# A change to a kernel

A Trainium2 kernel in raw Bass. Each change is traced through the code before it is run; then its result is given, and at the end why.

## The inputs

From the reference program:

~~~python
kernel_name = 'mk_lm_tower_d2_tok_ids1024_r4_20c446'
~~~

The reference program's inputs, by name, type and shape:

~~~text
x: int32 [16, 128]
L0_tok_weight: float32 [50257, 256]
L0_attn_Wqkv: float32 [768, 256]
L0_attn_bqkv: float32 [768]
L0_attn_Wout: float32 [256, 256]
L0_attn_bout: float32 [256]
L0_attn_gamma: float32 [256]
L0_attn_beta: float32 [256]
L0_ffn_CB: float32 [256, 256]
L0_ffn_SCB: float32 [256]
L0_ffn_bias: float32 [256]
L1_attn_Wq: float32 [256, 256]
L1_attn_bq: float32 [256]
L1_attn_Wk: float32 [256, 256]
L1_attn_bk: float32 [256]
L1_attn_Wv: float32 [256, 256]
L1_attn_bv: float32 [256]
L1_attn_Wo: float32 [256, 256]
L1_attn_bo: float32 [256]
L1_attn_proj: float32 [64, 16]
L1_attn_W1: float32 [1024, 256]
L1_attn_b1: float32 [1024]
L1_attn_W2: float32 [256, 1024]
L1_attn_b2: float32 [256]
L1_attn_g2: float32 [256]
L1_attn_be2: float32 [256]
L1_attn_g3: float32 [256]
L1_attn_be3: float32 [256]
L1_ffn_router_w: float32 [8, 256]
L1_ffn_expert_gate: float32 [8, 256, 512]
L1_ffn_expert_up: float32 [8, 256, 512]
L1_ffn_expert_down: float32 [8, 512, 256]
L1_ffn_shared_gate: float32 [256, 512]
L1_ffn_shared_up: float32 [256, 512]
L1_ffn_shared_down: float32 [512, 256]
~~~

## The kernel

This version passes the check below. Parts that the changes do not touch are left out, as marked.

~~~python
from contextlib import ExitStack
import concourse.bass as bass
from concourse import mybir
ALU = mybir.AluOpType
ACT = mybir.ActivationFunctionType
AX = mybir.AxisListType
F32 = mybir.dt.float32
F16 = mybir.dt.float16
F32R = mybir.dt.float32r
U32 = mybir.dt.uint32
I32 = mybir.dt.int32
MAX = bass.bass_isa.ReduceOp.max
P = 128
MOE_SLOTS = 2
# ... lines 15 to 22 stand in the diff
ROWS = ["v0_bias", "out0_bias", "gamma0", "beta0", "ffn0_scb", "ffn0_bias",
        "v1_bias", "out1_bias", "g2", "be2", "b2", "g3", "be3"]
def bass_lm_tower(nc, idx, table, w_qk0, w_v0, w_out0, cb, w_qk1, w_v1, w_out1, proj, w_ff1, w_ff2,
                  w_router, w_shared_gate, w_shared_up, w_shared_down, w_experts, rows, cols, ident, causal,
                  head_sum, before, out):
    D = table.shape[1]
    T = idx.shape[1]
    KD = D // P
    HEADS, DH = 16, D // 16
    PAIRS = HEADS // 2
    M = proj.shape[1]
    FF1 = w_ff1.shape[2]
    KF = FF1 // P
    F = w_shared_gate.shape[2]
    KE = F // P
    E = w_router.shape[2]
    V1 = DH + 1
# ... lines 40 to 47 left out
    with ExitStack() as ctx:
        def sb(name, shape, dt=F32):
            return ctx.enter_context(nc.sbuf_tensor(name, shape, dt))
        def sem(name):
            return ctx.enter_context(nc.semaphore(name))
# ... lines 53 to 58 left out
        id_sb = sb("id_sb", [P, P])
# ... lines 60 to 63 left out
        ln_eps = sb("ln_eps", [P, 1])
        cols_sb = sb("cols_sb", [P, cols.shape[1]])
        spare = [RESIDENT * EXPERT, E * EXPERT]
        def overlaid(k, n):
            at = spare[0]
# ... lines 69 to 84 left out
        row = {n: rows_sb[:, i, :] for i, n in enumerate(ROWS)}
        at = [0]
        def columns(n):
            at[0] += n
            return cols_sb[:, at[0] - n:at[0]]
# ... lines 90 to 94 left out
        partition = columns(1)
        yA, tmpA, preA = sb("yA", [P, D]), sb("tmpA", [P, D]), sb("preA", [P, D])
        yTA = sb("yTA", [P, KD, P])
# ... lines 98 to 104 stand in the diff
        qkB = sb("qkB", [P, 4, P])
# ... lines 106 to 116 stand in the diff
        gC = sb("gC", [P, F])
        tC = sb("tC", [P, F])
        hT = sb("hT", [P, KE, P])
# ... lines 120 to 127 stand in the diff
        top = sb("top", [P, 4])
        psA = ctx.enter_context(nc.psum_tensor("psA", [P, 3, 512], F32))
        psB = ctx.enter_context(nc.psum_tensor("psB", [P, 3, 512], F32))
        psC = ctx.enter_context(nc.psum_tensor("psC", [P, 2, 512], F32))
# ... lines 132 to 141 left out
        flatS = S_sb[:].rearrange("p b a n -> p (b a n)")
        tile_expert = sb("tile_expert", [P, SORTED_TILES], I32)[:]
        tile_row = sb("tile_row", [P, SORTED_TILES], I32)[:]
        sorted_dram = nc.dram_tensor("sorted_rows", [(E * SPAN + 1) * P, ROW], F32, kind="Internal").ap()
        names = """idx_loaded small_loaded vectors_loaded zero_ready consts_ready gathered_rest
# ... lines 147 to 157 stand in the diff
        pad_tile_stored table_ready xT_psum xT_ready eg_psum eu_psum
        tanh_eg eh_ready ehT_psum ehT_ready ey_psum ey_ready eg_ready
        table_step prepared unused""".split()
# ... lines 161 to 168 stand in the diff
        x_loaded = [sem(f"x_loaded{s}") for s in range(MOE_SLOTS)]
        home_loaded = [sem(f"home_loaded{s}") for s in range(MOE_SLOTS)]
        home_stored = [sem(f"home_stored{s}") for s in range(MOE_SLOTS)]
        xm = [yA[:], yB[:]]
        xT = [yTA[:], yTB[:]]
        eg1 = [kf[:].rearrange("p h m -> p (h m)")[:, 0:F], qf[:].rearrange("p h m -> p (h m)")[:, 0:F]]
        eg2 = [kf[:].rearrange("p h m -> p (h m)")[:, F:2 * F], qf[:].rearrange("p h m -> p (h m)")[:, F:2 * F]]
        eh = [xA[:], sqB[:]]
        ehT = [qkA[:], qkB[:]]
        ey = [tmpA[:], tmpB[:]]
        banks_of = [[psA[:, 0, :], psA[:, 1, :], psA[:, 2, :], psC[:, 0, :]],
                    [psB[:, 0, :], psB[:, 1, :], psB[:, 2, :], psC[:, 1, :]]]
        def flat(v):
# ... lines 182 to 189 stand in the diff
            return v.unsqueeze(2).broadcast_to([P, HEADS, n])
        def run_steps(engine, order):
            def step(u, active):
                for p, stage in order:
                    if p in active:
                        stage(u - p)
# ... lines 196 to 206 left out
        def _(sp):
            sp.dma_start(idx_sb[:], idx).then_inc(S["idx_loaded"], 16)
            for dst, src in ((id_sb[:], ident), (cols_sb[:], cols)):
                sp.dma_start(dst, src).then_inc(S["small_loaded"], 16)
            for dst, src in ((qk0_sb, w_qk0), (v0_sb, w_v0)):
                sp.dma_start(dst, src).then_inc(S["qkv0_loaded"], 16)
# ... lines 213 to 217 left out
            for h in range(8):
                sp.dma_start(proj_sb[DH * h:DH * h + DH, M * h:M * h + M], proj).then_inc(S["proj_loaded"], 16)
            for dst, src in ((cb_sb, cb), (qk1_sb, w_qk1), (v1w_sb, w_v1), (hsum_sb[:], head_sum), (out1_sb, w_out1)):
                sp.dma_start(dst, src).then_inc(S["middle_loaded"], 16)
            for dst, src in ((ff1_sb, w_ff1), (ff2_sb, w_ff2), (router_sb[:], w_router), (sg_sb, w_shared_gate),
                             (su_sb, w_shared_up), (sd_sb, w_shared_down), (before_sb[:], before)):
                sp.dma_start(dst, src).then_inc(S["last_loaded"], 16)
            sp.wait_ge(S["pads_ready"], 2)
            sp.dma_start(sorted_dram[E * SPAN * P:, :], pads[:]).then_inc(S["pad_tile_stored"], 16)
            def load_experts(first, last, done):
                for e in range(first, last):
                    sp.dma_start(we[:, e * EXPERT:(e + 1) * EXPERT], w_experts[e]).then_inc(S[done], 16)
# ... lines 230 to 274 left out
        def _(pool):
            pool.memset(pow_half[:], -0.5).then_inc(S["zero_ready"], 1)
            pool.memset(ln_eps[:], LN_EPS).then_inc(S["zero_ready"], 1)
            pool.memset(proj_sb[:], 0.0).then_inc(S["zero_ready"], 1)
# ... lines 279 to 286 stand in the diff
                pool.indirect_dma_start(out=H[:, t, :], out_offset=None, in_=table,
                                        in_offset=bass.IndirectOffsetOnAxis(ap=idx_sb[:, t:t + 1], axis=0)
                                        ).then_inc(done, 16)
# ... lines 290 to 294 left out
            for t in range(GATHERED_ALONE):
                gather(t, gathered[t])
            pool.wait_ge(S["zero_ready"], 3)
# ... lines 298 to 305 stand in the diff
            def ahead_A(t):
                if isinstance(t, int):
                    pool.wait_ge(S["vectors_loaded"], 16)
# ... lines 309 to 312 left out
                pool.tensor_tensor(preA[:], H[:, t, :], row["beta0"], ALU.add).then_inc(S["preA_ready"], 1)
            def ahead_A2(t):
                pool.tensor_tensor(preA[:], H[:, t, :], row["ffn0_bias"], ALU.add).then_inc(S["preA2_ready"], 1)
            def ahead_B(t):
                pool.wait_ge(src_ready[3], t + 1)
                pool.tensor_tensor(preB[:], yB[:], row["out1_bias"], ALU.add).then_inc(S["preB_ready"], 1)
# ... lines 319 to 322 left out
            def ahead_C(t):
                pool.wait_ge(S["x1_ready"], t + 1)
                pool.tensor_tensor(preC[:], x1[:], row["b2"], ALU.add).then_inc(S["preC_ready"], 1)
                pool.tensor_tensor(H[:, t, :], H[:, t, :], row["be3"], ALU.add).then_inc(S["hC_ahead"], 1)
            def scatter(t):
                pool.wait_ge(S["slot_ready"], t * 2 + 2)
                pool.wait_ge(S["tile_done"], t + 1)
                pool.sem_inc(S["unused"], 1)
# ... lines 331 to 337 stand in the diff
                (A, inverse_deviation(1)), (A, inverse_deviation(2)), (A, ahead_A2), (B, inverse_deviation(4)),
                (C, scatter),
# ... lines 340 to 358 left out
        def _(act):
            def operand(k, dst, src):
                def stage(t):
                    act.wait_ge(srcT_psum[k], t + 1)
                    act.activation(flat(dst[:]), src[:, 0:D], ACT.Copy).then_inc(srcT_ready[k], 1)
                return stage
            def round_before(t):
                if isinstance(t, int) and t == 0:
                    act.wait_ge(S["last_loaded"], 16 * 7)
                    act.activation(before16[:], before_sb[:], ACT.Copy).then_inc(S["before_ready"], 1)
            def exp_min(t):
                act.wait_ge(S["xmin_ready"], t + 1)
                act.activation(qz[:].rearrange("p a b n -> p (a b n)"), qz[:].rearrange("p a b n -> p (a b n)"),
                               ACT.Exp).then_inc(S["exp_ready"], 1)
            def square(t):
                act.wait_ge(S["qk1_ready"], t + 1)
                act.activation(flat(sqB[:]), flat(qkB[:]), ACT.Square).then_inc(S["square_ready"], 1)
            def high_qk(t):
                act.wait_ge(S["qk1_ready"], t + 1)
                act.activation(flat(qkR[:, 0]), flat(qkB[:]), ACT.Copy).then_inc(S["qk_high"], 1)
            def high_proj(t):
                if isinstance(t, int) and t == 0:
                    act.wait_ge(S["proj_scaled"], 1)
                    act.activation(projR[:, 0], proj_sb[:], ACT.Copy).then_inc(S["proj_high"], 1)
            def read_xk(t):
                act.wait_ge(S["xk_psum"], t + 1)
                act.activation(flat(kf[:]), psB[:, 1:3, :].rearrange("p b n -> p (b n)"), ACT.Copy
                               ).then_inc(S["xk_read"], 1)
            def exp_q(t):
                act.wait_ge(S["qexp_in"], t + 1)
                act.activation(flat(qf[:]), flat(qf[:]), ACT.Exp).then_inc(S["qfeat_ready"], 1)
            def exp_k(t):
                act.wait_ge(S["kexp_in"], t + 1)
                act.activation(flat(kf[:]), flat(kf[:]), ACT.Exp).then_inc(S["kexp_out"], 1)
            def read_qT(t):
# ... lines 394 to 399 stand in the diff
                    for f in range(4 * half, 4 * half + 4):
                        act.activation(ffT[:, f, :], psC[:, 1 - half, f % 4 * P:f % 4 * P + P], ACT.Relu,
                                       bias=b1_col[:, f:f + 1]).then_inc(S["ff_ready"], 1)
                return stage
            def tanh_top(t):
                act.wait_ge(S["logit_read"], t + 1)
                act.activation(top[:, 1:2], top[:, 0:1], ACT.Tanh, scale=0.5).then_inc(S["tanh_top"], 1)
            def tanh_gate(t):
                act.wait_ge(S["gate_psum"], t + 1)
                act.activation(tC[:], psC[:, 0, :], ACT.Tanh, scale=0.5).then_inc(S["tanh_gate"], 1)
            act.wait_ge(S["small_loaded"], 16 * 2)
# ... lines 411 to 419 stand in the diff
                    act.wait_ge(S["xT_psum"], j + 1)
                    act.activation(flat(xT[s]), banks_of[s][0][:, 0:D], ACT.Copy).then_inc(S["xT_ready"], 1)
            def expert_tiles(i, following):
# ... lines 423 to 427 left out
                for s, j in tiles_of(i):
                    act.wait_ge(S["ehT_psum"], j + 1)
                    act.activation(flat(ehT[s]), banks_of[s][3], ACT.Copy).then_inc(S["ehT_ready"], 1)
# ... lines 431 to 436 left out
        def _(dve):
            links = [0, 0, 0]
            def link(p, t, ins):
                links[p] += 1
                ins.then_inc(dve_step[p], 1)
                dve.wait_ge(dve_step[p], t * LINKS[p] + links[p])
            def begins(p):
                assert links[p] in (0, LINKS[p]), (p, links)
                links[p] = 0
            def norm_stats(k, p, src, t):
                dve.sem_inc(S["unused"], 1)
                link(p, t, dve.bn_stats(stats[:, k], src))
                dve.sem_inc(S["unused"], 1)
                dve.bn_aggr(mv[:, k], stats[:, k]).then_inc(var_ready[k], 1)
# ... lines 451 to 465 stand in the diff
                    dve.wait_ge(gathered[t], 16)
                else:
                    dve.wait_ge(S["gathered_rest"], 16 * (T - GATHERED_ALONE))
                norm_stats(0, 0, H[:, t, :], t)
            def a_norm(t):
                normalise(yA[:], H[:, t, :], 0, t).then_inc(src_ready[0], 1)
            def a_qkv(t):
                dve.wait_ge(S["qk0_psum"], t + 1)
                link(0, t, dve.tensor_tensor(xA[:], by4(psA[:, 1, :]), chunk_bias(qk0_bias, 4), ALU.add))
# ... lines 475 to 481 stand in the diff
                                                    in1=qz[:].rearrange("p a b n -> p (a b) n"),
                                                    op0=ALU.max, op1=ALU.add))
                for a in range(2):
                    link(0, t, dve.tensor_scalar(qz[:, :, a, :], qkA[:, 0:KD, :], FEAT_EPS, parity[:, a:a + 1],
                                                 ALU.add, ALU.mult))
                dve.tensor_scalar(qkA[:, KD:4, :], qkA[:, KD:4, :], FEAT_EPS, None,
                                  ALU.add).then_inc(S["qk0_ready"], 1)
            def a_mask(t):
                for b in range(4):
                    dve.wait_ge(S["scores_psum"], t * 4 + (b + 1))
# ... lines 492 to 500 stand in the diff
                norm_stats(1, 0, tmpA[:], t)
            def a_residual(t):
                link(0, t, normalise(tmpA[:], tmpA[:], 1, t))
                link(0, t, dve.tensor_tensor(tmpA[:], tmpA[:], row["gamma0"], ALU.mult))
                dve.wait_ge(S["preA_ready"], t + 1)
                link(0, t, dve.tensor_tensor(H[:, t, :], tmpA[:], preA[:], ALU.add))
                norm_stats(2, 0, H[:, t, :], t)
            def a_norm2(t):
                normalise(yA[:], H[:, t, :], 2, t).then_inc(src_ready[2], 1)
            def a_ffn(t):
# ... lines 511 to 513 left out
                link(0, t, dve.tensor_tensor(H[:, t, :], tmpA[:], preA[:], ALU.add))
# ... lines 515 to 517 left out
            def b_norm(t):
                normalise(yB[:], H[:, t, :], 3, t).then_inc(src_ready[3], 1)
            def b_qkv(t):
                dve.wait_ge(S["qk1_psum"], t + 1)
# ... lines 522 to 528 stand in the diff
                                  ).then_inc(S["qk_split"], 1)
            def b_kmax(t):
                dve.wait_ge(S["diag_psum"], t + 1)
                dve.tensor_copy(flat(diag[:]), psB[:, 0, 0:2 * HEADS]).then_inc(S["diag_read"], 1)
                dve.wait_ge(S["xk_read"], t + 1)
                dve.tensor_reduce(kmax[:, 0, :], kf[:], AX.X, ALU.max).then_inc(S["kmax_ready"], 1)
            def b_q(t):
                xq = psB[:, 0:2, :].rearrange("p b (h m) -> p (b h) m", m=M)
                dve.wait_ge(S["xq_psum"], t + 1)
                link(1, t, dve.tensor_reduce(qmax[:, 0, :], xq, AX.X, ALU.max))
                link(1, t, dve.tensor_tensor(qmax[:, 1, :], qmax[:, 0, :], diag[:, 0, :], ALU.add))
                dve.tensor_tensor(qf[:], xq, by_head(qmax[:, 1, :], M), ALU.subtract).then_inc(S["qexp_in"], 1)
            def b_k(t):
                dve.wait_ge(S["kmax_all"], t + 1)
                link(1, t, dve.tensor_tensor(kmax[:, 2, :], kmax[:, 1, :], diag[:, 1, :], ALU.add))
                dve.tensor_tensor(kf[:], kf[:], by_head(kmax[:, 2, :], M), ALU.subtract).then_inc(S["kexp_in"], 1)
            def b_keps(t):
                dve.wait_ge(S["kexp_out"], t + 1)
# ... lines 547 to 559 stand in the diff
                link(1, t, dve.tensor_tensor(tmpB[:], psB[:, 1, 0:D], preB[:], ALU.add))
                norm_stats(4, 1, tmpB[:], t)
            def b_x(t):
                link(1, t, normalise(tmpB[:], tmpB[:], 4, t))
                link(1, t, dve.tensor_tensor(tmpB[:], tmpB[:], row["g2"], ALU.mult))
                dve.tensor_tensor(x1[:], tmpB[:], row["be2"], ALU.add).then_inc(S["x1_ready"], 1)
# ... lines 566 to 571 left out
            def c_residual(t):
# ... lines 573 to 577 left out
            def c_norm(t):
                normalise(yC[:], H[:, t, :], 6, t).then_inc(src_ready[6], 1)
            def c_logits(t):
# ... lines 581 to 584 left out
            def c_choose(t):
# ... lines 586 to 589 left out
            def c_slot(t):
# ... lines 591 to 599 left out
            def c_hidden(t):
                dve.wait_ge(S["tanh_top"], t + 1)
# ... lines 602 to 604 left out
                dve.wait_ge(S["tanh_gate"], t + 1)
                link(2, t, dve.scalar_tensor_tensor(out=gC[:], in0=tC[:], scalar=1.0, in1=psC[:, 0, :],
                                                    op0=ALU.add, op1=ALU.mult))
                dve.wait_ge(S["up_psum"], t + 1)
                dve.scalar_tensor_tensor(out=flat(hT[:]), in0=gC[:], scalar=0.5, in1=psC[:, 1, :],
                                         op0=ALU.mult, op1=ALU.mult).then_inc(S["hT_ready"], 1)
            def c_down(t):
                dve.wait_ge(S["down_psum"], t + 1)
                link(2, t, dve.tensor_tensor(send[:, D:2 * D], psC[:, 0, 0:D], H[:, t, :], ALU.add))
                dve.sem_inc(S["tile_done"], 1)
            def prepare(t):
# ... lines 616 to 622 stand in the diff
                    dve.wait_ge(S["prepared"], 3)
            def prepare_proj(t):
                if isinstance(t, int) and t == 0:
                    dve.wait_ge(S["proj_loaded"], 16 * 8)
                    dve.tensor_scalar(proj_sb[:], proj_sb[:], float(DH) ** -0.25, None,
                                      ALU.mult).then_inc(S["proj_scaled"], 1)
            def low_proj(t):
                if isinstance(t, int) and t == 0:
                    dve.wait_ge(S["proj_high"], 1)
                    dve.tensor_tensor(projR[:, 1], proj_sb[:], projR[:, 0].bitcast(F32), ALU.subtract
                                      ).then_inc(S["proj_split"], 1)
            dve.wait_ge(S["small_loaded"], 16 * 2)
# ... lines 635 to 643 stand in the diff
                steps[0] += 1
                ins.then_inc(S["table_step"], 1)
                dve.wait_ge(S["table_step"], steps[0])
            first_tile, need, behind = rt[:, 0:E], rt[:, E:2 * E], [rt[:, 2 * E:3 * E], rt[:, 3 * E:4 * E]]
            count, shift = rt[:, 4 * E:5 * E], rt[:, 5 * E:6 * E]
# ... lines 649 to 661 left out
            src, d = need, 1
            while d < E:
                dst = behind[0] if src is not behind[0] else behind[1]
                then(dve.tensor_copy(dst[:, 0:d], src[:, 0:d]))
                then(dve.tensor_tensor(dst[:, d:E], src[:, d:E], src[:, 0:E - d], ALU.add))
                src, d = dst, 2 * d
# ... lines 668 to 683 left out
            def expert_tiles(i):
                for s, j in tiles_of(i):
                    dve.wait_ge(S["tanh_eg"], j + 1)
                    dve.scalar_tensor_tensor(out=eg2[s], in0=eg1[s], scalar=1.0, in1=banks_of[s][1],
                                             op0=ALU.add, op1=ALU.mult).then_inc(S["eg_ready"], 1)
                    dve.wait_ge(S["eg_ready"], j + 1)
                    dve.wait_ge(S["eu_psum"], j + 1)
                    dve.scalar_tensor_tensor(out=flat(eh[s]), in0=eg2[s], scalar=0.5, in1=banks_of[s][2],
                                             op0=ALU.mult, op1=ALU.mult).then_inc(S["eh_ready"], 1)
# ... lines 693 to 701 left out
        def _(pe):
            def matmul(o, a, b, start, stop):
                return pe.matmul(o, a, b, start=start, stop=stop)
            def transposed(k, dst, src):
                def stage(t):
                    pe.wait_ge(S["x1_ready"] if k == 5 else src_ready[k], t + 1)
                    if k == 5:
                        pe.wait_ge(S["tile_done"], t)
                    for c in range(KD):
                        ins = pe.transpose(dst[:, c * P:(c + 1) * P], src[:, c * P:(c + 1) * P], id_sb[:])
                    ins.then_inc(srcT_psum[k], 1)
                return stage
            def by_token(o, a, b, chunks):
                for c in range(chunks):
                    ins = matmul(o, a[:, c, :], b[:, c, :], c == 0, c == chunks - 1)
                return ins
            def by_channel(bank, yT, w, blocks):
                for n, m in enumerate(blocks):
                    for c in range(KD):
                        ins = matmul(bank[:, n * P:(n + 1) * P], w[:, c, m * P:(m + 1) * P], yT[:, c, :],
                                     c == 0, c == KD - 1)
                return ins
            def a_qkv(t):
                pe.wait_ge(srcT_ready[0], t + 1)
                by_channel(psA[:, 1, :], yTA, qk0_sb, range(4)).then_inc(S["qk0_psum"], 1)
                by_token(psA[:, 2, 0:D], yTA, v0_sb, KD).then_inc(S["v0_psum"], 1)
            def a_scores(b):
# ... lines 729 to 735 stand in the diff
                    for half in range(2):
                        ins = matmul(psA[:, b % 3, half * 256:half * 256 + 256], qkA[rows_of, KD + half, :],
# ... lines 738 to 753 stand in the diff
            def a_ffn(t):
                pe.wait_ge(srcT_ready[2], t + 1)
                by_token(psA[:, 1, 0:D], yTA, cb_sb, KD).then_inc(S["ffn0_psum"], 1)
            def b_qkv(t):
                pe.wait_ge(srcT_ready[3], t + 1)
                by_channel(psB[:, 1, :], yTB, qk1_sb, range(4)).then_inc(S["qk1_psum"], 1)
                by_token(psB[:, 2, 0:D], yTB, v1w_sb, KD).then_inc(S["v1_psum"], 1)
            def features(bank, chunk):
                for n, (x, w) in enumerate(((0, 0), (0, 1), (1, 0))):
                    ins = matmul(bank, qkR[:, x, chunk, :], projR[:, w], n == 0, n == 2)
                return ins
            def b_diag(t):
                pe.wait_ge(S["square_ready"], t + 1)
                for c in range(4):
                    ins = matmul(psB[:, 0, 8 * c:8 * c + 8], sqB[:, c, :], hsum_sb[:], True, True)
                ins.then_inc(S["diag_psum"], 1)
            def b_k(t):
                pe.wait_ge(S["v1_ready"], t + 1)
                pe.wait_ge(S["qk_split"], t + 1)
                for c in range(KD):
                    ins = features(psB[:, 1 + c, :], KD + c)
                ins.then_inc(S["xk_psum"], 1)
            def b_q(t):
                pe.wait_ge(S["diag_read"], t + 1)
                pe.wait_ge(S["xk_read"], t + 1)
                for c in range(KD):
                    ins = features(psB[:, c, :], c)
                ins.then_inc(S["xq_psum"], 1)
            def b_qT(t):
                pe.wait_ge(S["qfeat_ready"], t + 1)
                for pair in range(PAIRS):
                    ins = pe.transpose(psB[:, pair // 4, pair % 4 * P:pair % 4 * P + P],
                                       flat(qf[:])[:, pair * P:(pair + 1) * P], id_sb[:])
                ins.then_inc(S["qT_psum"], 1)
            def b_ctx(quarter):
                def stage(t):
# ... lines 790 to 810 stand in the diff
            def c_ff1(half):
                def stage(t):
                    pe.wait_ge(srcT_ready[5], t + 1)
                    by_channel(psC[:, 1 - half, :], yTC, ff1_sb, range(4 * half, 4 * half + 4)
                               ).then_inc(S["ff1_psum"], 1)
                return stage
            def c_ff2(half):
                def stage(t):
                    pe.wait_ge(S["ff_ready"], t * KF + KF)
                    for c in range(KF // 2 * half, KF // 2 * (half + 1)):
                        ins = matmul(psC[:, 1, 0:D], ffT[:, c, :], ff2_sb[:, c, :], c == 0, c == KF - 1)
                    ins.then_inc(S["ff2_psum"], 1)
                return stage
            def c_gate(t):
                pe.wait_ge(srcT_ready[6], t + 1)
                by_token(psC[:, 1, 0:E], yTC, router_sb, KD).then_inc(S["logit_psum"], 1)
                by_channel(psC[:, 0, :], yTC, sg_sb, range(KE)).then_inc(S["gate_psum"], 1)
            def c_up(t):
                pe.wait_ge(S["logit_read"], t + 1)
                by_channel(psC[:, 1, :], yTC, su_sb, range(KE)).then_inc(S["up_psum"], 1)
            def c_count(t):
# ... lines 832 to 834 left out
                matmul(psC[:, 1, E:2 * E], ones_sb[:], onehot[:], True, True).then_inc(S["count_psum"], 1)
            def c_down(t):
                pe.wait_ge(S["hT_ready"], t + 1)
                by_token(psC[:, 0, 0:D], hT, sd_sb, KE).then_inc(S["down_psum"], 1)
            def once(stage, name, value):
                def first(t):
                    if not isinstance(t, int) or t == 0:
                        pe.wait_ge(S[name], value)
                    stage(t)
                return first
            pe.wait_ge(S["small_loaded"], 16 * 2)
            run_steps(pe, [
                (C, transposed(5, psC[:, 0, :], x1)), (C, once(c_ff1(0), "last_loaded", 16 * 7)),
# ... lines 848 to 859 stand in the diff
            pe.wait_ge(S["experts_loaded"], 16 * RESIDENT)
            pe.wait_ge(S["late_loaded"], 16 * (E - RESIDENT))
            def transpose_x(i):
                for s, _ in tiles_of(i):
                    pe.wait_ge(x_loaded[s], i * 16 + 16)
                    for c in range(KD):
                        ins = pe.transpose(banks_of[s][0][:, c * P:(c + 1) * P], xm[s][:, c * P:(c + 1) * P], id_sb[:])
                    ins.then_inc(S["xT_psum"], 1)
            def expert_tiles(i, following):
                expert = [pe.value_load(tile_expert[0:1, bass.ds(j, 1)], min_val=0, max_val=E - 1)
                          for _, j in tiles_of(i)]
                for s, j in tiles_of(i):
                    pe.wait_ge(S["xT_ready"], j + 1)
                    for b, at, done in ((1, GATE, "eg_psum"), (2, UP, "eu_psum")):
                        for c in range(KD):
                            ins = matmul(banks_of[s][b], xT[s][:, c, :],
                                         we[:, bass.ds(expert[s] * EXPERT + (at + c * F), F)], c == 0, c == KD - 1)
                        ins.then_inc(S[done], 1)
                for k in following:
                    transpose_x(k)
                for s, j in tiles_of(i):
                    pe.wait_ge(S["eh_ready"], j + 1)
                    for c in range(KE):
                        ins = pe.transpose(banks_of[s][3][:, c * P:(c + 1) * P], eh[s][:, c, :], id_sb[:])
                    ins.then_inc(S["ehT_psum"], 1)
                for s, j in tiles_of(i):
                    pe.wait_ge(S["ehT_ready"], j + 1)
                    for c in range(KE):
                        ins = matmul(banks_of[s][3][:, 0:D], ehT[s][:, c, :],
                                     we[:, bass.ds(expert[s] * EXPERT + (DOWN + c * D), D)], c == 0, c == KE - 1)
                    ins.then_inc(S["ey_psum"], 1)
# ... lines 891 to 896 left out
def kernel(**inputs):
# ... lines 898 to 905 left out
    D = a["L0_tok_weight"].shape[1]
    E = a["L1_ffn_router_w"].shape[0]
# ... lines 908 to 949 left out
~~~

## The check

Each version is built for the chip and then run in the instruction-level simulator with its race detector on. The run must end, and the outputs must be finite and agree with the reference within bounds. A version can fail by a data race, a semaphore race, a deadlock, NaN or inf, wrong values, a read of memory that it has not written, or a refusal by the build. The simulator fills memory that was never written with NaN and refuses most reads of bytes that still belong to an earlier tile.

## Change 1, to the kernel above

~~~diff
--- before.py
+++ after.py
@@ -15,8 +15,9 @@
 PIECES = 3
 LN, TR = 7, 7
 A, B, C = range(PIECES)
+LN_PIECE = [A, A, A, B, B, C, C]
 GATHERED_ALONE = 3
-LINKS = [15, 10, 20]
+LINKS = [13, 8, 20]
 LN_EPS = 1e-5
 FEAT_EPS = 1e-4
 EPS_K = 1e-4
@@ -98,7 +99,10 @@
         qkA = sb("qkA", [P, 4, P])
         xA = sb("xA", [P, 4, P])
         qz = sb("qz", [P, KD, 2, P])
-        voA = sb("voA", [P, HEADS, V1])
+        vz = sb("vz", [P, 2, D])
+        den_oneA = sb("den_oneA", [P, 4, 32])
+        rdenA = sb("rdenA", [P, 2, 4, 2])
+        denA, rdenTA = yA[:, 0:P], tmpA
         S_sb = sb("S_sb", [P, 4, 4, P])
         yB, tmpB, preB = sb("yB", [P, D]), sb("tmpB", [P, D]), sb("preB", [P, D])
         yTB = sb("yTB", [P, KD, P])
@@ -106,11 +110,13 @@
         sqB = sb("sqB", [P, 4, P])
         qkR = sb("qkR", [P, 2, 4, P], F32R)
         projR = sb("projR", [P, 2, 8 * M], F32R)
-        voB = sb("voB", [P, HEADS, V1])
+        voB = sb("voB", [P, PAIRS, 2, 32])
+        rdenB = sb("rdenB", [P, HEADS])
+        denB, rdenTB = yB, tmpB
         kf = sb("kf", [P, HEADS, M])
         qf = sb("qf", [P, HEADS, M])
         qfT = sb("qfT", [P, PAIRS, P])
-        ctxbd = sb("ctxbd", [P, PAIRS, 2 * V1])
+        ctxbd = sb("ctxbd", [P, PAIRS, 2, 32])
         x1, yC, tmpC, preC = sb("x1", [P, D]), sb("yC", [P, D]), sb("tmpC", [P, D]), sb("preC", [P, D])
         yTC = sb("yTC", [P, KD, P])
         ffT = sb("ffT", [P, KF, P])
@@ -120,8 +126,6 @@
         stats = sb("stats", [P, 7, 6])
         mv = sb("mv", [P, 7, 2])
         rstd = sb("rstd", [P, 7, 2])
-        denA = sb("denA", [P, 2, HEADS])
-        denB = sb("denB", [P, 2, HEADS])
         diag = sb("diag", [P, 2, HEADS])
         kmax = sb("kmax", [P, 3, HEADS])
         qmax = sb("qmax", [P, 2, HEADS])
@@ -147,11 +151,12 @@
         qkv0_loaded out0_loaded middle_loaded last_loaded proj_loaded proj_scaled proj_high proj_split
         before_ready qk_high qk_split
         experts_loaded late_loaded
-        qk0_psum v0_psum xmin_ready exp_ready qk0_ready v0_ready scores_psum scores_masked heads0_psum
-        out0_psum preA_ready
+        qk0_psum v0_psum xmin_ready exp_ready qk0_ready v0_ready scores_psum scores_masked den0_psum
+        den0_out den0T_psum rden0_ready rden0_wide rden0T_psum rden0T_out out0_psum preA_ready
         ffn0_psum preA2_ready qk1_psum v1_psum qk1_ready v1_ready square_ready diag_psum diag_read
         xk_psum xk_read kmax_ready kmax_all kexp_in kexp_out kfeat_ready xq_psum qexp_in qfeat_ready
-        qT_psum qT_ready ctx_psum ctx_ready heads1_psum preB_ready out1_psum
+        qT_psum qT_ready ctx_psum ctx_ready den1_psum den1_out den1T_psum rden1_ready rden1_wide
+        rden1T_psum rden1T_out preB_ready out1_psum
         x1_ready preC_ready hC_ahead ff1_psum ff_ready ff2_psum
         logit_psum logit_read tanh_top gate_psum up_psum tanh_gate hT_ready down_psum tile_done
         onehot_ready count_psum slot_ready scattered pads_ready pads_known pads_stored
@@ -161,8 +166,8 @@
         S = {n: sem(n) for n in names}
         var_ready = [sem(f"var{k}_ready") for k in range(LN)]
         rstd_ready = [sem(f"rstd{k}_ready") for k in range(LN)]
-        src_ready = [sem(f"src{k}_ready") for k in range(TR)]
-        srcT_psum = [sem(f"src{k}T_psum") for k in range(TR)]
+        src_ready = {k: sem(f"src{k}_ready") for k in (0, 2, 3, 6)}
+        srcT_psum = {k: sem(f"src{k}T_psum") for k in (0, 2, 3, 5, 6)}
         srcT_ready = [sem(f"src{k}T_ready") for k in range(TR)]
         dve_step = [sem(f"dve_step_{x}") for x in "ABC"]
         gathered = [sem(f"gathered{t}") for t in range(GATHERED_ALONE)]
@@ -182,8 +187,6 @@
             return v.rearrange("p a n -> p (a n)")
         def by4(v):
             return v.rearrange("p (a n) -> p a n", a=4)
-        def heads(b):
-            return b[:, 0:HEADS * V1].rearrange("p (h v) -> p h v", h=HEADS)
         def chunk_bias(col, n):
             return col.unsqueeze(2).broadcast_to([P, n, P])
         def by_head(v, n):
@@ -279,8 +282,12 @@
             pool.memset(pads[:], 0.0).then_inc(S["pads_ready"], 1)
             pool.memset(ones_sb[:], 1.0).then_inc(S["consts_ready"], 1)
             pool.memset(ctxbd[:], 0.0).then_inc(S["consts_ready"], 1)
-            pool.memset(voA[:], 1.0).then_inc(S["consts_ready"], 1)
+            pool.memset(vz[:], 0.0).then_inc(S["consts_ready"], 1)
+            pool.memset(den_oneA[:], 0.0).then_inc(S["consts_ready"], 1)
             pool.memset(voB[:], 1.0).then_inc(S["consts_ready"], 1)
+            pool.wait_ge(S["consts_ready"], 5)
+            for i in range(4):
+                pool.memset(den_oneA[:, i, i:i + 1], 1.0).then_inc(S["consts_ready"], 1)
             pool.wait_ge(S["pads_ready"], 1)
             pool.memset(pads[:, 2 * D:ROW].bitcast(U32), NOWHERE).then_inc(S["pads_ready"], 1)
             def gather(t, done):
@@ -298,8 +305,9 @@
             def inverse_deviation(k):
                 def stage(t):
                     pool.wait_ge(var_ready[k], t + 1)
-                    pool.tensor_tensor(rstd[:, k, 0:1], mv[:, k, 1:2], ln_eps[:], ALU.add).then_inc(pool_ln[k], 1)
-                    pool.wait_ge(pool_ln[k], t + 1)
+                    p = LN_PIECE[k]
+                    pool.tensor_tensor(rstd[:, k, 0:1], mv[:, k, 1:2], ln_eps[:], ALU.add).then_inc(pool_ln[p], 1)
+                    pool.wait_ge(pool_ln[p], t * LN_PIECE.count(p) + 1 + LN_PIECE[:k].count(p))
                     pool.tensor_tensor(rstd[:, k, 1:2], rstd[:, k, 0:1], pow_half[:],
                                        ALU.pow).then_inc(rstd_ready[k], 1)
                 return stage
@@ -331,7 +339,7 @@
                 pool.indirect_dma_start(out=sorted_dram, in_=send[:], in_offset=None,
                                         out_offset=bass.IndirectOffsetOnAxis(ap=slot_u[:], axis=0)
                                         ).then_inc(S["scattered"], 16)
-            pool_ln = [sem(f"pool_ln{k}") for k in range(LN)]
+            pool_ln = [sem(f"pool_ln_{x}") for x in "ABC"]
             run_steps(pool, [
                 (C, ahead_C), (B, inverse_deviation(3)), (A, inverse_deviation(0)), (A, ahead_A), (B, ahead_B),
                 (B, reduce_kmax), (C, inverse_deviation(5)), (C, inverse_deviation(6)), (A, gather_rest),
@@ -394,6 +402,28 @@
                 act.wait_ge(S["qT_psum"], t + 1)
                 act.activation(flat(qfT[:]), psB[:, 0:2, :].rearrange("p b n -> p (b n)"),
                                ACT.Copy, bias=EPS_K).then_inc(S["qT_ready"], 1)
+            def read_den0(t):
+                act.wait_ge(S["den0_psum"], t + 1)
+                act.activation(denA, psA[:, 1, D:D + P], ACT.Copy, bias=4 * FEAT_EPS).then_inc(S["den0_out"], 1)
+            def widen_rden0(t):
+                act.wait_ge(S["rden0_ready"], t + 1)
+                act.activation(rdenTA[:].rearrange("p (h c) -> p h c", h=HEADS),
+                               by_head(rdenA[:].rearrange("p f b a -> p (f b a)"), DH), ACT.Copy
+                               ).then_inc(S["rden0_wide"], 1)
+            def read_rden0(t):
+                act.wait_ge(S["rden0T_psum"], t + 1)
+                act.activation(rdenTA[:], psA[:, 0, 0:D], ACT.Copy).then_inc(S["rden0T_out"], 1)
+            def read_den1(t):
+                act.wait_ge(S["den1_psum"], t + 1)
+                act.wait_ge(S["preB_ready"], t + 1)
+                act.activation(denB[:], psB[:, 2, D:2 * D], ACT.Copy).then_inc(S["den1_out"], 1)
+            def widen_rden1(t):
+                act.wait_ge(S["rden1_ready"], t + 1)
+                act.activation(rdenTB[:].rearrange("p (h c) -> p h c", h=HEADS), by_head(rdenB[:], DH), ACT.Copy
+                               ).then_inc(S["rden1_wide"], 1)
+            def read_rden1(t):
+                act.wait_ge(S["rden1T_psum"], t + 1)
+                act.activation(rdenTB[:], psB[:, 1, 0:D], ACT.Copy).then_inc(S["rden1T_out"], 1)
             def relu(half):
                 def stage(t):
                     act.wait_ge(S["ff1_psum"], t * 2 + (half + 1))
@@ -411,9 +441,9 @@
             run_steps(act, [
                 (C, operand(5, yTC, psC[:, 0, :])), (B, operand(3, yTB, psB[:, 0, :])),
                 (A, operand(0, yTA, psA[:, 0, :])), (B, square), (B, high_qk), (C, relu(0)), (A, exp_min),
-                (C, relu(1)), (B, read_xk), (B, exp_q), (B, exp_k), (A, operand(1, yTA, psA[:, 2, :])),
-                (A, round_before), (B, read_qT), (C, operand(6, yTC, psC[:, 0, :])), (C, tanh_top), (C, tanh_gate),
-                (B, operand(4, yTB, psB[:, 0, :])), (A, high_proj), (A, operand(2, yTA, psA[:, 0, :])),
+                (C, relu(1)), (B, read_xk), (B, exp_q), (B, exp_k), (A, read_den0), (A, widen_rden0), (A, read_rden0),
+                (A, round_before), (B, read_qT), (B, read_den1), (C, operand(6, yTC, psC[:, 0, :])), (C, tanh_top),
+                (B, widen_rden1), (C, tanh_gate), (B, read_rden1), (A, high_proj), (A, operand(2, yTA, psA[:, 0, :])),
             ])
             def read_xT(i):
                 for s, j in tiles_of(i):
@@ -451,15 +481,8 @@
             def normalise(dst, src, k, t):
                 dve.wait_ge(rstd_ready[k], t + 1)
                 return dve.tensor_scalar(dst, src, mv[:, k, 0:1], rstd[:, k, 1:2], ALU.subtract, ALU.mult)
-            def weighted_mean(p, t, bank, den, eps, dst, k):
-                h = heads(bank)
-                link(p, t, dve.tensor_scalar(den[:, 0, :], h[:, :, DH], eps, None, ALU.add))
-                link(p, t, dve.reciprocal(den[:, 1, :], den[:, 0, :]))
-                dve.tensor_tensor(dst[:].rearrange("p (h c) -> p h c", h=HEADS), h[:, :, 0:DH],
-                                  by_head(den[:, 1, :], DH), ALU.mult).then_inc(src_ready[k], 1)
-            def values(dst, bank, bias, done):
-                dve.tensor_tensor(dst[:, :, 0:DH], bank[:, 0:D].rearrange("p (h c) -> p h c", h=HEADS),
-                                  bias.rearrange("p (h c) -> p h c", h=HEADS), ALU.add).then_inc(S[done], 1)
+            def by_parity(v):
+                return v.rearrange("p (g a c) -> p a g c", a=2, c=DH)
             def a_stats(t):
                 begins(0)
                 if isinstance(t, int) and t < GATHERED_ALONE:
@@ -475,7 +498,9 @@
                 dve.tensor_scalar(qz[:].rearrange("p a b n -> p (a b) n"), xA[:], 0.0, None,
                                   ALU.min).then_inc(S["xmin_ready"], 1)
                 dve.wait_ge(S["v0_psum"], t + 1)
-                values(voA, psA[:, 2, :], row["v0_bias"], "v0_ready")
+                for a in range(2):
+                    dve.tensor_tensor(by_parity(vz[:, a, :])[:, a], by_parity(psA[:, 2, 0:D])[:, a],
+                                      by_parity(row["v0_bias"])[:, a], ALU.add).then_inc(S["v0_ready"], 1)
             def a_elu(t):
                 dve.wait_ge(S["exp_ready"], t + 1)
                 link(0, t, dve.scalar_tensor_tensor(out=qkA[:], in0=xA[:], scalar=0.0,
@@ -492,9 +517,14 @@
                     dve.tensor_tensor(S_sb[:, b], by4(psA[:, b % 3, :]),
                                       causal_sb[:].unsqueeze(1).broadcast_to([P, 4, P]), ALU.mult
                                       ).then_inc(S["scores_masked"], 1)
+            def a_rden(t):
+                dve.wait_ge(S["den0T_psum"], t + 1)
+                dve.reciprocal(rdenA[:].rearrange("p f b a -> p b f a"),
+                               psA[:, 2, 0:P].rearrange("p (b r) -> p b r", b=4)[:, :, 0:4].rearrange(
+                                   "p b (f a) -> p b f a", f=2)).then_inc(S["rden0_ready"], 1)
             def a_mean(t):
-                dve.wait_ge(S["heads0_psum"], t * 4 + 4)
-                weighted_mean(0, t, psA[:, 1, :], denA, 4 * FEAT_EPS, tmpA, 1)
+                dve.wait_ge(S["rden0T_out"], t + 1)
+                dve.tensor_tensor(flat(yTA[:]), psA[:, 1, 0:D], rdenTA[:], ALU.mult).then_inc(srcT_ready[1], 1)
             def a_out(t):
                 dve.wait_ge(S["out0_psum"], t + 1)
                 link(0, t, dve.tensor_tensor(tmpA[:], psA[:, 0, 0:D], row["out0_bias"], ALU.add))
@@ -522,7 +552,9 @@
                 dve.tensor_tensor(qkB[:], by4(psB[:, 1, :]), chunk_bias(qk1_bias, 4), ALU.add
                                   ).then_inc(S["qk1_ready"], 1)
                 dve.wait_ge(S["v1_psum"], t + 1)
-                values(voB, psB[:, 2, :], row["v1_bias"], "v1_ready")
+                dve.tensor_tensor(voB[:, :, 0, :], psB[:, 2, 0:D].rearrange("p (q c) -> p q c", q=PAIRS),
+                                  row["v1_bias"].rearrange("p (q c) -> p q c", q=PAIRS),
+                                  ALU.add).then_inc(S["v1_ready"], 1)
             def b_low_qk(t):
                 dve.wait_ge(S["qk_high"], t + 1)
                 dve.tensor_tensor(flat(qkR[:, 1]), flat(qkB[:]), flat(qkR[:, 0]).bitcast(F32), ALU.subtract
@@ -547,13 +579,17 @@
                 dve.tensor_scalar(kf[:], kf[:], EPS_K, None, ALU.add).then_inc(S["kfeat_ready"], 1)
             def b_ctx(t):
                 dve.wait_ge(S["ctx_psum"], t * 4 + 4)
-                pairs = psB[:, 2, 0:PAIRS * 2 * V1].rearrange("p (a v) -> p a v", a=PAIRS)
+                pairs = psB[:, 2, :].rearrange("p (q n v) -> p q n v", q=PAIRS, n=2)
                 for a in range(2):
-                    dve.tensor_copy(ctxbd[M * a:M * a + M, :, V1 * a:V1 * a + V1],
-                                    pairs[M * a:M * a + M, :, V1 * a:V1 * a + V1]).then_inc(S["ctx_ready"], 1)
+                    dve.tensor_copy(ctxbd[M * a:M * a + M, :, :, DH * a:DH * a + DH],
+                                    pairs[M * a:M * a + M, :, :, DH * a:DH * a + DH]).then_inc(S["ctx_ready"], 1)
+            def b_rden(t):
+                dve.wait_ge(S["den1T_psum"], t + 1)
+                dve.reciprocal(rdenB[:], psB[:, 0, 0:D].rearrange("p (h c) -> p h c", h=HEADS)[:, :, 0]
+                               ).then_inc(S["rden1_ready"], 1)
             def b_mean(t):
-                dve.wait_ge(S["heads1_psum"], t * 4 + 4)
-                weighted_mean(1, t, psB[:, 2, :], denB, 0.0, tmpB, 4)
+                dve.wait_ge(S["rden1T_out"], t + 1)
+                dve.tensor_tensor(flat(yTB[:]), psB[:, 2, 0:D], rdenTB[:], ALU.mult).then_inc(srcT_ready[4], 1)
             def b_out(t):
                 dve.wait_ge(S["out1_psum"], t + 1)
                 dve.wait_ge(S["preB_ready"], t + 1)
@@ -616,7 +652,7 @@
                 if isinstance(t, int) and t == 0:
                     dve.tensor_copy(base[:], start_row).then_inc(S["prepared"], 1)
                     dve.tensor_copy(token[:], partition).then_inc(S["prepared"], 1)
-                    dve.wait_ge(S["consts_ready"], 4)
+                    dve.wait_ge(S["consts_ready"], 9)
                     dve.wait_ge(S["vectors_loaded"], 16)
                     dve.tensor_scalar(row["ffn0_scb"], row["ffn0_scb"], 1.0 / 127.0, None,
                                       ALU.mult).then_inc(S["prepared"], 1)
@@ -635,9 +671,9 @@
             run_steps(dve, [
                 (B, b_stats), (A, a_stats), (B, b_norm), (A, a_norm), (A, prepare), (B, b_qkv), (A, a_qkv),
                 (B, b_low_qk), (A, a_elu), (B, b_kmax), (A, prepare_proj), (A, a_mask), (B, b_q), (B, b_k), (C, c_ff),
-                (B, b_keps), (A, a_mean), (C, c_residual), (B, b_ctx), (C, c_norm), (A, a_out), (B, b_mean),
-                (A, a_residual), (C, c_logits), (C, c_choose), (A, a_norm2), (C, c_hidden), (B, b_out), (C, c_slot),
-                (B, b_x), (A, a_ffn), (A, low_proj), (C, c_down),
+                (B, b_keps), (A, a_rden), (A, a_mean), (C, c_residual), (B, b_ctx), (C, c_norm), (B, b_rden), (A, a_out),
+                (B, b_mean), (A, a_residual), (C, c_logits), (C, c_choose), (A, a_norm2), (C, c_hidden), (B, b_out),
+                (C, c_slot), (B, b_x), (A, a_ffn), (A, low_proj), (C, c_down),
             ])
             steps = [0]
             def then(ins):
@@ -729,7 +765,7 @@
                 def stage(t):
                     if b == 0:
                         pe.wait_ge(S["qk0_ready"], t + 1)
-                        pe.wait_ge(S["v0_ready"], t + 1)
+                        pe.wait_ge(S["v0_ready"], t * 2 + 2)
                     if b == 3:
                         pe.wait_ge(S["scores_masked"], t * 4 + 1)
                     rows_of = slice(32 * b, 32 * b + 32)
@@ -738,16 +774,29 @@
                                      qz[rows_of, half].rearrange("p a n -> p (a n)"), True, True)
                     ins.then_inc(S["scores_psum"], 1)
                 return stage
-            def a_heads(b):
-                def stage(t):
-                    pe.wait_ge(S["scores_masked"], t * 4 + max(b + 1, 2))
-                    for half in range(2):
-                        for a in range(2):
-                            h = 2 * (4 * half + b) + a
-                            ins = matmul(heads(psA[:, 1, :])[:, h, :], S_sb[:, b, 2 * half + a, :], voA[:, h, :],
-                                         True, True)
-                    ins.then_inc(S["heads0_psum"], 1)
-                return stage
+            def a_num(t):
+                pe.wait_ge(S["v0_ready"], t * 2 + 2)
+                pe.wait_ge(S["scores_masked"], t * 4 + 4)
+                for half in range(2):
+                    for a in range(2):
+                        for b in range(4):
+                            at = half * P + 32 * b
+                            ins = matmul(psA[32 * b:32 * b + 32, 1, half * P:half * P + P], vz[:, a, at:at + 32],
+                                         S_sb[:, b, 2 * half + a, :], a == 0, a == 1)
+            def a_den(t):
+                for i in range(4):
+                    for b in range(4):
+                        ins = matmul(psA[32 * b:32 * b + 32, 1, D:D + P], den_oneA[:, i, :], S_sb[:, b, i, :],
+                                     i == 0, i == 3)
+                ins.then_inc(S["den0_psum"], 1)
+            def a_denT(t):
+                pe.wait_ge(S["den0_out"], t + 1)
+                pe.transpose(psA[:, 2, 0:P], denA, id_sb[:]).then_inc(S["den0T_psum"], 1)
+            def a_rdenT(t):
+                pe.wait_ge(S["rden0_wide"], t + 1)
+                for half in range(2):
+                    ins = pe.transpose(psA[:, 0, half * P:half * P + P], rdenTA[:, half * P:half * P + P], id_sb[:])
+                ins.then_inc(S["rden0T_psum"], 1)
             def a_out(t):
                 pe.wait_ge(srcT_ready[1], t + 1)
                 by_token(psA[:, 0, 0:D], yTA, out0_sb, KD).then_inc(S["out0_psum"], 1)
@@ -790,21 +839,30 @@
                     if quarter == 0:
                         pe.wait_ge(S["kfeat_ready"], t + 1)
                     for pair in range(2 * quarter, 2 * quarter + 2):
-                        ins = matmul(psB[:, 2, pair * 2 * V1:(pair + 1) * 2 * V1],
-                                     flat(kf[:])[:, pair * P:(pair + 1) * P],
-                                     flat(voB[:, 2 * pair:2 * pair + 2, :]), True, True)
+                        ins = matmul(psB[:, 2, pair * 64:pair * 64 + 64], flat(kf[:])[:, pair * P:(pair + 1) * P],
+                                     flat(voB[:, pair]), True, True)
                     ins.then_inc(S["ctx_psum"], 1)
                 return stage
-            def b_heads(quarter):
-                def stage(t):
-                    if quarter == 0:
-                        pe.wait_ge(S["ctx_ready"], t * 2 + 2)
-                        pe.wait_ge(S["qT_ready"], t + 1)
-                    for pair in range(2 * quarter, 2 * quarter + 2):
-                        ins = matmul(psB[:, 2, pair * 2 * V1:(pair + 1) * 2 * V1], qfT[:, pair, :],
-                                     ctxbd[:, pair, :], True, True)
-                    ins.then_inc(S["heads1_psum"], 1)
-                return stage
+            def b_heads(t):
+                pe.wait_ge(S["ctx_ready"], t * 2 + 2)
+                pe.wait_ge(S["qT_ready"], t + 1)
+                for n in range(2):
+                    for pair in range(PAIRS):
+                        i, j = pair // 4, pair % 4
+                        at = n * D + i * P
+                        ins = matmul(psB[32 * j:32 * j + 32, 2, at:at + P], ctxbd[:, pair, n, :], qfT[:, pair, :],
+                                     True, True)
+                ins.then_inc(S["den1_psum"], 1)
+            def b_denT(t):
+                pe.wait_ge(S["den1_out"], t + 1)
+                for c in range(KD):
+                    ins = pe.transpose(psB[:, 0, c * P:(c + 1) * P], denB[:, c * P:(c + 1) * P], id_sb[:])
+                ins.then_inc(S["den1T_psum"], 1)
+            def b_rdenT(t):
+                pe.wait_ge(S["rden1_wide"], t + 1)
+                for c in range(KD):
+                    ins = pe.transpose(psB[:, 1, c * P:(c + 1) * P], rdenTB[:, c * P:(c + 1) * P], id_sb[:])
+                ins.then_inc(S["rden1T_psum"], 1)
             def b_out(t):
                 pe.wait_ge(srcT_ready[4], t + 1)
                 by_token(psB[:, 1, 0:D], yTB, out1_sb, KD).then_inc(S["out1_psum"], 1)
@@ -848,12 +906,11 @@
                 (B, transposed(3, psB[:, 0, :], yB)), (A, transposed(0, psA[:, 0, :], yA)),
                 (B, once(b_qkv, "middle_loaded", 16 * 5)), (A, once(a_qkv, "qkv0_loaded", 16 * 2)), (B, b_diag),
                 (C, c_ff1(1)), (B, once(b_k, "proj_split", 1)), (A, once(a_scores(0), "out0_loaded", 16 * 2)),
-                (A, a_scores(1)), (B, b_q), (A, a_scores(2)), (A, a_scores(3)), (A, a_heads(0)), (C, c_ff2(0)),
-                (A, a_heads(1)), (C, c_ff2(1)), (A, a_heads(2)), (A, a_heads(3)), (B, b_qT), (B, b_ctx(0)),
-                (A, transposed(1, psA[:, 2, :], tmpA)), (B, b_ctx(1)), (B, b_ctx(2)), (B, b_ctx(3)), (A, a_out),
-                (B, b_heads(0)), (B, b_heads(1)), (C, transposed(6, psC[:, 0, :], yC)), (B, b_heads(2)),
-                (B, b_heads(3)), (C, c_gate), (B, transposed(4, psB[:, 0, :], tmpB)), (C, c_up), (B, b_out),
-                (A, transposed(2, psA[:, 0, :], yA)), (C, once(c_count, "before_ready", 1)),
+                (A, a_scores(1)), (B, b_q), (A, a_scores(2)), (A, a_scores(3)), (C, c_ff2(0)), (C, c_ff2(1)),
+                (A, a_num), (A, a_den), (B, b_qT), (A, a_denT), (B, b_ctx(0)), (B, b_ctx(1)), (A, a_rdenT),
+                (B, b_ctx(2)), (B, b_ctx(3)), (A, a_out), (C, transposed(6, psC[:, 0, :], yC)), (B, b_heads),
+                (C, c_gate), (B, b_denT), (C, c_up), (B, b_rdenT),
+                (A, transposed(2, psA[:, 0, :], yA)), (C, once(c_count, "before_ready", 1)), (B, b_out),
                 (A, once(a_ffn, "middle_loaded", 16 * 5)), (C, c_down),
             ])
             pe.wait_ge(S["table_ready"], 1)
~~~

### Trace

1. The hunks in order.
   - LN_PIECE is new and LINKS goes from [15, 10, 20] to [13, 8, 20].
   - SBUF: voA gives way to vz, den_oneA and rdenA. denA and rdenTA alias yA[:, 0:P] and tmpA. voB and ctxbd are reshaped, rdenB is added, and denB and rdenTB alias yB and tmpB.
   - Semaphores: den/rden names are added and heads0/heads1 removed. src_ready and srcT_psum become dicts.
   - Pool: consts_ready now reaches 9. pool_ln goes from seven to three.
   - ACT: six copy stages are added and operand(1) and operand(4) removed, in a new order.
   - DVE: v0_ready counts 2 per tile. a_rden and b_rden are added. a_mean and b_mean write yTA and yTB. The order is new.
   - PE: a_num, a_den, a_denT, a_rdenT, one b_heads, b_denT and b_rdenT, in a new order.

2. Counts. weighted_mean held two links per piece, so 15-2=13 and 10-2=8 match LINKS. consts_ready: ones, ctxbd, vz, den_oneA and voB give 5, the pool waits for 5, and four memsets give 9, which `prepare` awaits. pool_ln for A: k=0,1,2 wait for t*3+1, +2, +3, so tile 0 has 1,2,3 and tile 7 has 22,23,24. The one issuing engine waits after each increment, so no value is ambiguous. The key sets (0,2,3,6) and (0,2,3,5,6) cover the printed uses, and k=5 takes x1_ready.

3. Piece A indices. a_num writes rows 32b..32b+31 of bank 1 with channels half*128+32b onward; vz[:, a] is zero outside parity a, so the two matmuls add the two heads. Does a start flag clear an open group? The Trainium skill's PSUM page says clearing covers the whole bank on the written quadrants. Per quadrant, half 0 ends before half 1 starts, and a_den starts only after both. Each group is closed by then.

4. a_den puts S column sums in row 32b+i, and the other rows are zero plus the bias. After a_denT, a_rden reads columns 32b+2f+a into rdenA[f, b, a], which is head 8f+2b+a. That agrees with h = 2*(4*half+b)+a. Widening by 16 and transposing gives the yTA channel layout, so the multiplication matches.

5. Piece A hazards. read_den0 writes yA after den0_psum, so PE has already transposed yA. DVE rewrites yA in a_norm2, after a_rden has seen den0T_psum. Bank 0 holds score slots 0 and 3; scores_masked t*4+4 precedes a_num. a_rdenT writes bank 0, ACT reads it, and a_out reuses it after srcT_ready[1]. tmpA passes DVE, ACT, PE, ACT, DVE, each handoff with its own semaphore. These accesses are ordered.

6. Piece B contents. voB slot 0 holds 32 value channels and slot 1 holds ones from the pool. ctx uses 8*64=512 columns, exactly one bank. b_heads fills quadrants 0..3 of psB bank 2: n=0 columns 0..255, n=1 columns 256..511, all start=True with one matmul per group. read_den1 awaits preB_ready, which protects the pool's read of yB. b_rden reads one column per head, 16 values for rdenB. Values and ownership agree.

7. Can the three queues satisfy each other inside one step? Take u=2: A tile 2, B tile 1, C tile 0. PE's tail is a_out, transposed(6), b_heads, c_gate, b_denT, c_up, b_rdenT. DVE's is b_ctx, c_norm, b_rden, a_out, b_mean, a_residual, c_logits, c_choose. ACT's is read_qT, read_den1, operand(6), tanh_top, widen_rden1, tanh_gate, read_rden1.

8. First part of the walk. src_ready[6] lets transposed(6) run and b_heads raises den1_psum. ACT read_den1 then operand(6) run, so c_gate runs and raises logit_psum. b_denT runs on den1_out, and DVE b_rden raises rden1_ready to 2. PE then reaches c_up, whose first line is `pe.wait_ge(S["logit_read"], t + 1)`, needing 1. ACT reaches tanh_top, with `act.wait_ge(S["logit_read"], t + 1)`, also needing 1.

9. DVE does a_out and reaches b_mean: `dve.wait_ge(S["rden1T_out"], t + 1)`, needing 2. That increment is in ACT's read_rden1, behind tanh_top in ACT's order. It also needs rden1T_psum from PE's b_rdenT, which stands behind c_up and awaits rden1_wide, itself behind tanh_top.

10. Could logit_read rise before b_mean? Its line is among those left out. The logits exist in psC only after c_gate, which needs c_norm. The printed DVE stages between c_norm and b_mean are b_rden and a_out, and neither touches logit_read. The skill's PSUM page rules out a pool read of PSUM, and the ACT stages listed contain no logit read before tanh_top. The remaining place is c_logits or later on DVE, behind b_mean. The cycle holds.

11. Do peeled steps avoid it? At u=0 and u=1, C is not active. B alone at u=1 has no logit wait, so b_mean is satisfied. From u=2 the first joint step blocks, and T is 16 tiles, so that step exists. Before the change b_mean awaited heads1_psum, raised ahead of c_up and independent of ACT, so the same DVE order was harmless.

12. SBUF growth is about 3.3 KiB per partition (vz and den_oneA 2560 bytes for voA's 1088, ctxbd and voB about 960 each, small ones offset); the total cannot be formed from the printed lines. Semaphores grow by 12 names less 9 array entries, a net 3. Each new operand has legal partitions, and each DVE multiply has a single PSUM input.

13. Ranked: arithmetic and memory order appear sound. The certain fault is the wait cycle at the first step with B and C active: DVE at b_mean, ACT at tanh_top, PE at c_up. It does not depend on timing. The forecast is a hang.

Verdict before the run: it deadlocks (chance of passing: 4 in 100).

### Result

The version deadlocked.

~~~text
DeadlockException: Deadlock detected!
simulate(): machine quiescent with 48 timeline(s) still parked — deadlock:
  core 0 I-1262: parked on SemWait { wait: SyncWait { sync_type: semaphore, id: 165, ant_name: Some("rden1T_out"), wait_mode: sem_ge_reg, wait_value: None, wait_reg: Some("DVE_DVE_run_steps_fori_1073_i_snap_1076") }, receive_overhead_ns: 7 }
  core 0 I-2125: parked on SemWait { wait: SyncWait { sync_type: semaphore, id: 175, ant_name: Some("logit_read"), wait_mode: sem_ge_reg, wait_value: None, wait_reg: Some("PE_tmp_1908") }, receive_overhead_ns: 29 }
[cut]
~~~

## Trying a fix

Steps 9 and 10 found this cycle. The message parks I-1262 on `rden1T_out` under a DVE register and I-2125 on `logit_read` under a PE register; the rest is cut. DVE's `b_mean` must follow the logit read, likely in `c_logits`, so placing it after `c_choose` suffices.

~~~diff
--- before.py
+++ after.py
@@ -673,5 +673,5 @@
                 (B, b_low_qk), (A, a_elu), (B, b_kmax), (A, prepare_proj), (A, a_mask), (B, b_q), (B, b_k), (C, c_ff),
                 (B, b_keps), (A, a_rden), (A, a_mean), (C, c_residual), (B, b_ctx), (C, c_norm), (B, b_rden), (A, a_out),
-                (B, b_mean), (A, a_residual), (C, c_logits), (C, c_choose), (A, a_norm2), (C, c_hidden), (B, b_out),
+                (A, a_residual), (C, c_logits), (C, c_choose), (B, b_mean), (A, a_norm2), (C, c_hidden), (B, b_out),
                 (C, c_slot), (B, b_x), (A, a_ffn), (A, low_proj), (C, c_down),
             ])
~~~

With `logit_read` raised before DVE waits in `b_mean`, `c_up` and `tanh_top` can proceed, then `widen_rden1`, `b_rdenT` and `read_rden1`. Piece B keeps its order `b_rden`, `b_mean`, `b_out`, and its link count. PE needs `b_mean` only at `b_out`, after `c_count`. The remaining risk is an unseen wait in `c_logits` or `c_choose`, or a race in a later joint step that the hang hid; a pass is likely. Chance of passing: 85 in 100.

The patched version passed the check.

The run confirms that the patched order ends with right values; it was not run on a chip. The wait cycle is cured, and only the early place of `b_mean` is given up. "must follow" is too strong: putting `tanh_top` behind `read_rden1` and `c_up` behind `b_rdenT` would also break this cycle (not run). Both the place of the logit read and the patch's sufficiency rested on left-out lines.

## Why change 1 failed

The deciding rule comes from the code: each engine meets its waits in listed order, so a wait must not stand ahead of a stage that its own producers need. Before the change `heads1_psum` protected `b_mean`: PE raised it ahead of `c_gate` and `c_up`, whatever the logits did. A chip would hang too; the Trainium skill's page on debugging hangs names unsatisfiable semaphore waits as a cause.

The trace in hindsight. Steps 8 to 10 decided it, and the message confirms the DVE and PE ends of the cycle.

Step 11, "B alone at u=1": A's tile 1 is active there too, since stages run as `stage(u - p)`. Step 11, "independent of ACT": `heads1_psum` needed `qT_ready`, which ACT's `read_qT` raises; that stage stands before `tanh_top`, so the order was still harmless. Step 12, "about 3.3 KiB": 1472 + 1920 - 128 = 3264 bytes, about 3.2 KiB.

Step 10 placed the `logit_read` increment although its line is left out; the parked PE wait and the repair support it. The patched version's pass backs steps 3 to 6 for the simulator only.

To carry over. When a stage's wait is added, moved or replaced by a longer round trip through other engines, walk all the interleaved stage lists for one step with every piece active. Check that neither the new producers nor anything ahead of them needs, directly or through other engines, an increment that the waiting engine raises only after the new wait.
